# A change to a kernel

A Trainium2 kernel in raw Bass. Each change is traced through the code before it is run; then its result is given, and at the end why.

## The kernel

This version passes the check below. Parts that the changes do not touch are left out, as marked.

~~~python
import math
from contextlib import ExitStack
import concourse.bass as bass
from concourse import mybir
F32 = mybir.dt.float32
F16 = mybir.dt.float16
I32 = mybir.dt.int32
U32 = mybir.dt.uint32
ALU = mybir.AluOpType
ACT = mybir.ActivationFunctionType
X_AXIS = mybir.AxisListType.X
P = 128
# ... lines 13 to 15 left out
def build(nc, x, ctxT, mask, WqT, bq, Wk, bk, Wv, bv, w_routerT, gate_up, down, w_gateT, w_upT, w_downT,
          fm_wT, fm_b, fc_wT, fc_b, centroidsT, expert_biases, Ws_up, Ws_down, W_up, W_down, out):
    TOK, D = x.shape
# ... lines 19 to 21 left out
    KC = D // P
# ... lines 23 to 27 left out
    E1, _, F1 = W_up.shape
# ... lines 29 to 36 left out
    NX1 = 192
    assert NX0 >= E0 - 1 + TOK // P and NX1 >= E1 - 1 + TOK * TOP1 // P
    RING = 8
    GROUPS0, GROUPS1 = COLS0 // RING, NX1 // RING
# ... lines 41 to 48 left out
    AHEAD = 16
    HELD = 24
# ... lines 51 to 53 left out
    with ctx:
# ... lines 55 to 58 left out
        for shared, names in (
# ... lines 60 to 69 left out
            ("query1_psum", ("xn3T_ps", "qf_ps")),
            ("norm3_steps", ("x2", "stats3", "mv3", "var3", "xn3", "x2b")),
            ("norm4_steps", ("x3", "stats4", "mv4", "var4", "xn4")),
            ("router1_steps", ("hs1", "biased", "best1", "rep1", "sel1", "sig_d1", "place1", "sig1")),
            ("weights1_steps", ("w_exp1", "w_sig", "w_sel", "w_sum")),
            ("shares1_steps", ("w_sume", "w_inv")),
            ("keys1_steps", ("key1", "sel_sum1", "slots1", "slot1")),
            ("places1_psum", ("count1_ps", "end1_ps", "expert1_ps", "row1_ps")),
            ("places1_steps", ("count1", "ntiles1", "tiles1", "start1", "began1", "active1", "origin1", "first1", "shift1",
                               "row1", "row_of1", "expert_of1")),
            ("gates1_steps", ("idx_y", "w_col")),
            ("route_psum", ("count_ps", "base_ps", "end_ps", "row_ps")),
            ("route_steps", ("count", "ntiles", "end", "key_all", "key", "slot_i", "hi_i", "hi", "lo_", "lo")),
        ):
            for i, name in enumerate(names):
                STEPS[name] = (shared, i + 1, len(names))
        def tiles0(k):
            return (NX0 - k + RING - 1) // RING
        def turns0(n):
            return RING - 1 if isinstance(n, int) and n == GROUPS0 - 1 else RING
        LATER = {}
        for k in range(RING):
            LATER[f"x1_in{k}"] = (f"rows_out{k}", 16 * tiles0(k))
        for i in range(4):
            LATER[f"sums_in{i}"] = (f"w0_in{i}", 32 * ((NX0 - i + 3) // 4))
        for i, (name, loads) in enumerate((("ctx_in", NB + 6), ("mask_in", 1), ("ffn0_in", 4), ("small1_in", 6))):
# ... lines 96 to 103 stand in the diff
            name = LATER[name][0] if name in LATER else name
            if name not in sems:
                sems[name] = ctx.enter_context(nc.semaphore(name))
            return sems[name]
        def nth(name, n):
            if name in LATER:
                return n + LATER[name][1]
            if name not in STEPS:
# ... lines 112 to 117 stand in the diff
        ident = sb("ident", [P, P])
        tri = sb("tri", [P, P], F16)
        triinc = sb("triinc", [P, P], F16)
        ones16 = sb("ones16", [P, P], F16)
        ones_row = sb("ones_row", [1, P])
        iota16 = sb("iota16", [P, NX1], F16)
        step128 = sb("step128", [P, NT])
        token_id = sb("token_id", [P, NT])
        neg_half = sb("neg_half", [P, NT])
        stats = sb("stats", [P, 6])
        mv_all = sb("mv_all", [P, NT, 2])
        rstd_all = sb("rstd_all", [P, NT])
        mv = sb("mv", [P, 2])
        var_eps = sb("var_eps", [P, 1])
        rstd = sb("rstd", [P, 1])
        stats4 = sb("stats4", [P, 6])
        mv4 = sb("mv4", [P, 2])
        var4 = sb("var4", [P, 1])
        rstd4 = sb("rstd4", [P, 1])
        small = sb("small", [P, 64])
        yg_odd = sb("yg_odd", [P, D])
        rank = sb("rank", [P, NT, E0])
        sel = sb("sel", [P, NT, E1], F16)
        weight = sb("weight", [P, NT, E1])
        sel_sum = sb("sel_sum", [P, E1], F16)
        tiles_of = sb("tiles_of", [P, 6])
        tiles16 = sb("tiles16", [P, 1 + P], F16)
        ended = sb("ended", [P, NX1], F16)
# ... lines 146 to 152 left out
        expert_of = sb("expert_of", [1, NX1], I32)
# ... lines 154 to 158 left out
        pos1 = sb("pos1", [1, NX1])
# ... lines 160 to 162 left out
        row_of = sb("row_of", [1, NX1], I32)
        w_col = sb("w_col", [P, AHEAD])
        idx_y = sb("idx_y", [P, AHEAD], I32)
# ... lines 166 to 184 left out
        R = sb("R", [P, E1 * KC * P + E1 * D])
# ... lines 186 to 217 left out
        msk = r(TPB, S2)
        xn1, xn1T, s0, p0, p0T = r(D), r(KC, P), r(S2), r(2, P), r(2, P)
        xn2, xn2T, xs0 = r(D), r(KC, P), r(D)
        th0, a0, h0 = r(F0), r(F0), r(FC0, P)
        g0, y0 = r(RING, D), r(RING, D)
        x0T, sg0, e0T = r(2, KC, P), r(2, F0), r(2, FC0, P)
        key0 = r(NT, E0)
        head_at = r(HG, SL)
        one_lo0 = r(4 * P // 2).bitcast(F16).rearrange("p (k n) -> p k n", k=4)
        one_hi0 = r(4 * COLS0 // 2).bitcast(F16).rearrange("p (k n) -> p k n", k=4)
        NUP = E1 * KC * F1
        w_up1 = R[:, 0:NUP].rearrange("p (e c f) -> p e c f", e=E1, c=KC)
        w_dn1 = R[:, NUP:NUP + E1 * D].rearrange("p (e d) -> p e d", e=E1)
        LATE = 24
        r = carver(R, NUP + (E1 - LATE) * D)
        prob = r(2, S2 * HG)
        probT, leftT = r(2, HG, P), r(2, P)
        yg_even, xn3, xn3T, qf = r(D), r(D), r(KC, P), r(2, NG, P)
        ofT, oT, inv_wide = r(NG, P), r(NG, P), r(NH, FD)
        th1, hs1T = r(P), r(P)
        q = carver(Q)
        kbd, vb, vl = q(NB, NH, S2), q(NB, NH, FD), q(NB, NH, FD)
        fcw, wsu, wsd, cen = q(NG, D), q(KC, F1), q(D), q(KC, E1)
        fcb, ebb = q(D), q(E1)
        fm2, fmr, fmc, fmk = q(2, P), q(P), q(1), q(1)
        xn4T = q(KC, P)
# ... lines 244 to 250 stand in the diff
        def bank(b):
            return PS[:, b, :]
        x_t = x.rearrange("(t p) d -> p t d", p=P)
        out_t = out.rearrange("(t p) d -> t p d", p=P)
# ... lines 255 to 260 stand in the diff
                body(t)
            body(NT - 1)
        def group_loop(eng, groups, body):
            body(0)
            with eng.Fori(1, groups - 1, 1) as n:
                body(n)
            body(groups - 1)
        def xn4(t):
            return pay[:, t % PAY, 0:D]
        def yg(u):
            return yg_odd[:, :] if u % 2 else yg_even
        def row(ap, t):
            return ap[:, bass.ts(t, 1), :].rearrange("p a d -> p (a d)")
        @block.sync
        def _(sp):
            for b in range(NB):
                sp.dma_start(cT[:, b], chunks(ctxT[b])).then_inc(S("ctx_in"), 16)
            for dst, src in ((wk, Wk), (wq, WqT), (wv, Wv)):
                sp.dma_start(dst, chunks(src)).then_inc(S("ctx_in"), 16)
            sp.dma_start(bkc, bk).then_inc(S("ctx_in"), 16)
            sp.dma_start(bqc, bq).then_inc(S("ctx_in"), 16)
            sp.dma_start(bvb, bv.partition_broadcast(P)).then_inc(S("ctx_in"), 16)
            sp.dma_start(msk, mask.rearrange("(t p) k -> p t k", p=P)).then_inc(S("mask_in"), 16)
            for dst, src in ((wr, w_routerT), (wg, w_gateT), (wu, w_upT), (wd, w_downT)):
                sp.dma_start(dst, chunks(src)).then_inc(S("ffn0_in"), 16)
            for dst, src in ((fcw, fc_wT), (wsu, Ws_up), (cen, centroidsT)):
# ... lines 287 to 303 left out
            def load0(n, k):
# ... lines 305 to 307 left out
                if some(j - WB + 1):
                    sp.wait_ge(S("dn0"), j - WB + 1)
                e = sp.value_load(expert_of[0:1, bass.ts(j, 1)], min_val=0, max_val=E0 - 1)
                gu, dn = expert_w[k % WB]
                sp.dma_start(gu, gate_up[bass.ts(e, 1), :, :].rearrange("a (c p) f -> p (a c) f", p=P)).then_inc(S(f"w0_in{k % WB}"), 16)
                sp.dma_start(dn, down[bass.ts(e, 1), :, :].rearrange("a (c p) f -> p (a c) f", p=P)).then_inc(S(f"w0_in{k % WB}"), 16)
            def out0(n, k):
                sp.wait_ge(S("y0"), n * RING + k + 1)
                sp.dma_start(routed0[bass.ts(n * RING + k, P), :], y0[:, k]).then_inc(S(f"rows_out{k}"), 16)
# ... lines 317 to 326 left out
                out0(GROUPS0 - 1, k)
            sp.wait_ge(S("y0"), NX0)
            for k in range(RING):
                sp.wait_ge(S(f"rows_out{k}"), 16 * tiles0(k))
                sp.wait_ge(S(f"rows_in{k}"), 16 * GROUPS0)
            sp.wait_ge(S("setup1_done"), 1)
            EB = 8
            for i in range(2):
                sp.wait_ge(S(f"yg{i}"), 16)
            for e in range(0, E1, EB):
                for c in range(KC):
                    sp.dma_start(w_up1[:, e:e + EB, c], W_up[e:e + EB, c * P:(c + 1) * P].rearrange("e p f -> p e f")).then_inc(S("w1_in"), 16)
            for e in range(0, E1, EB):
                if e == E1 - LATE:
                    sp.wait_ge(S("o_ps"), NG * NT)
                if e == E1 - EB:
                    sp.wait_ge(S("attention1_done"), 1)
                sp.dma_start(w_dn1[:, e:e + EB], W_down[e:e + EB].rearrange("e f d -> f e d")).then_inc(S("w1_in"), 16)
            sp.wait_ge(S("row_of1"), nth("row_of1", 1))
            for j in range(NX1):
                if j % RING == 0:
                    _, at = nc.values_load_multi_w_load_instructions(row_of[0:1, j:j + RING], engines=(sp.engine,), min_val=0, max_val=E1 * QROWS - P,
                                                                     skip_runtime_bounds_check_because="the row names whole tiles of the regions alone")
                if j == 0:
                    for i in range(PAY):
                        sp.wait_ge(S(f"queued{i}"), 16 * TOP1 * (NT // PAY))
# ... lines 353 to 359 stand in the diff
                sp.wait_ge(S(f"placed{k}"), nth(f"placed{k}", 16 * (NX1 // RING)))
            for t in range(NT):
                if t >= SUMS:
                    sp.wait_ge(S("final"), t - SUMS + 1)
                sp.dma_start(sums1[:, t % SUMS], routed1[DUMPS + t * P * TOP1:DUMPS + (t + 1) * P * TOP1, :].rearrange("(p k) d -> p k d", k=TOP1)).then_inc(S(f"sums_in{t % SUMS}"), 16)
            sp.wait_ge(S("out_stored"), 16 * NT)
        def route_totals(pe, E, L):
            pe.wait_ge(S("sel_total"), L + 1)
            pe.matmul(bank(0)[0:E, 0:1], sel_sum[:, 0:E], ones16[:, 0:1], start=True, stop=True).then_inc(S("count_ps"), 1)
        def route_bases(pe, E, L):
            pe.wait_ge(S("tiles"), 2 * (L + 1))
            pe.matmul(bank(1)[:, 0:E], tiles16[0:E, 1:1 + P], tri[0:E, 0:E], start=True, stop=True).then_inc(S("base_ps"), 1)
            pe.matmul(bank(2)[0:E, 0:1], triinc[0:E, 0:E], tiles16[0:E, 0:1], start=True, stop=True).then_inc(S("end_ps"), 1)
        def route_row(pe, E, NX, L):
            pe.wait_ge(S("ended"), L + 1)
            pe.matmul(bank(3)[0:1, 0:NX], ones16[0:E, 0:1], ended[0:E, 0:NX], start=True, stop=True).then_inc(S("row_ps"), 1)
        def scalar_makes(k, L):
            return L == 1 and k % 2 == 1
        def route_vector(dve, key, one_lo, one_hi, E, NX, per, L):
            n = NT * per
            dve.wait_ge(S("count_ps"), nth("count_ps", L + 1))
            dve.tensor_copy(tiles_of[0:E, 0:1], bank(0)[0:E, 0:1]).then_inc(S("count"), 1)
            dve.wait_ge(S("count"), nth("count", L + 1))
            dve.tensor_scalar(small[0:E, 0:NT], step128[0:E, :], tiles_of[0:E, 0:1], 0.0, ALU.is_lt, ALU.add,
                              accum_out=tiles_of[0:E, 1:2]).then_inc(S("ntiles"), 1)
            dve.wait_ge(S("ntiles"), nth("ntiles", L + 1))
            dve.tensor_copy(tiles16[0:E, 0:1], tiles_of[0:E, 1:2]).then_inc(S("tiles"), 1)
            dve.tensor_scalar(tiles16[0:E, 1:1 + P], ones16[0:E, :], tiles_of[0:E, 1:2], None, ALU.mult).then_inc(S("tiles"), 1)
            dve.wait_ge(S("base_ps"), nth("base_ps", L + 1))
            dve.tensor_scalar(base[:, 0:E], bank(1)[:, 0:E], float(P), 1.0, ALU.mult, ALU.add).then_inc(S("base"), 1)
# ... lines 390 to 396 left out
            dve.tensor_tensor(key, key, sel[:, :, 0:E], ALU.mult).then_inc(S("key"), 1)
# ... lines 398 to 412 left out
            dve.tensor_scalar(slot_lo[:, 0:n], slot_hi[:, 0:n], -float(P), -1.0, ALU.mult, ALU.add).then_inc(S("lo_"), 1)
# ... lines 414 to 416 left out
            def pair4(i, t=None):
                for k in range(4):
# ... lines 419 to 421 left out
                    if not scalar_makes(k, L):
                        dve.tensor_scalar(one_lo[:, k, :], iota16[:, 0:P], slot_lo[:, bass.ts(m, 1)], None, ALU.is_equal).then_inc(S("one_lo"), 1)
                    tok = token_id[:, bass.ts(m if t is None else t, 1)]
                    dve.tensor_scalar(one_hi[:, k, 0:NX], iota16[:, 0:NX], slot_hi[:, bass.ts(m, 1)], tok, ALU.is_equal, ALU.mult).then_inc(S("one_hi"), 1)
# ... lines 426 to 440 left out
        def _(pe):
# ... lines 442 to 466 left out
            def xn1_T(u):
# ... lines 468 to 470 left out
                for c in range(KC):
                    i = pe.transpose(bank(0)[:, c * P:(c + 1) * P], xn1[:, c * P:(c + 1) * P], ident[:, :])
# ... lines 473 to 480 left out
            def probs0_T(u):
# ... lines 482 to 484 left out
                for c in range(2):
                    i = pe.transpose(bank(2)[:, c * P:(c + 1) * P], p0[:, c, :], ident[:, :])
# ... lines 487 to 494 left out
            def xn2_T(u):
# ... lines 496 to 498 left out
                for c in range(KC):
                    i = pe.transpose(bank(4)[:, c * P:(c + 1) * P], xn2[:, c * P:(c + 1) * P], ident[:, :])
# ... lines 501 to 521 left out
            def down0(t, half):
                if half == 0:
                    pe.wait_ge(S("h0"), nth("h0", t + 1))
                    pe.wait_ge(S("rank0"), nth("rank0", t + 1))
                for f in range(half * FC0 // 2, (half + 1) * FC0 // 2):
                    i = pe.matmul(bank(7)[:, 0:D], h0[:, f, :], wd[:, f, :], start=(f == 0), stop=(f == FC0 - 1))
                if half == 1:
# ... lines 529 to 586 left out
            def keep_clock(n, b=3):
                for _ in range(n):
                    pe.matmul(bank(b)[:, 0:P], ident[:, :], ident[:, :], start=True, stop=True)
# ... lines 590 to 607 left out
            def x0_T(n, k):
# ... lines 609 to 611 left out
                if some(j - 1):
                    pe.wait_ge(S("x0T"), j - 1)
                for c in range(KC):
                    i = pe.transpose(bank(4 + p)[:, c * P:(c + 1) * P], g0[:, k, c * P:(c + 1) * P], ident[:, :])
                i.then_inc(S("x0T_ps"), 1)
            def gate_up0(n, k):
# ... lines 618 to 620 left out
                pe.wait_ge(S("x0T"), j + 1)
                if some(j - 1):
                    pe.wait_ge(S("e0T"), j - 1)
                for half in range(2):
                    for f in range(FC0):
                        for c in range(KC):
                            at = half * F0 + f * P
                            i = pe.matmul(bank(2 * half + p)[:, f * P:(f + 1) * P], expert_w[k % WB][0][:, c, at:at + P], x0T[:, p, c, :], start=(c == 0), stop=(c == KC - 1))
                    i.then_inc(S("eg0_ps" if half == 0 else "eu0_ps"), 1)
            def expert_down0(n, k):
                j = n * RING + k
                p = k % 2
                pe.wait_ge(S("e0T"), j + 1)
                if some(j - 1):
                    pe.wait_ge(S("y0"), j - 1)
                for f in range(FC0):
                    i = pe.matmul(bank(6 + p)[:, 0:D], e0T[:, p, f, :], expert_w[k % WB][1][:, f, :], start=(f == 0), stop=(f == FC0 - 1))
                i.then_inc(S("dn0"), 1)
# ... lines 639 to 659 left out
            pe.wait_ge(S("sg0x"), NX0)
            pe.wait_ge(S("x0T"), NX0)
            pe.wait_ge(S("y0"), NX0)
# ... lines 663 to 671 left out
            def xn3_T(u):
# ... lines 673 to 677 left out
                for c in range(KC):
                    i = pe.transpose(bank(5)[:, c * P:(c + 1) * P], xn3[:, c * P:(c + 1) * P], ident[:, :])
# ... lines 680 to 697 left out
            def probs1_T(t, g):
# ... lines 699 to 703 left out
                for h in range(HG):
                    i = pe.transpose(bank(4)[:, h * P:(h + 1) * P], prob[:, p].rearrange("p (k h) -> p h k", h=HG)[:, h, 0:P], ident[:, :])
# ... lines 706 to 712 left out
                pe.transpose(bank(5)[0:SL * HG, 0:P], prob[:, p, P * HG:S2 * HG], ident[:, :]).then_inc(S("leftT_ps"), 1)
# ... lines 714 to 727 left out
            def inv_T(t):
# ... lines 729 to 732 left out
                for g in range(NG):
                    i = pe.transpose(bank(7)[:, g * P:(g + 1) * P], inv_wide[:, HG * g:HG * (g + 1), :].rearrange("p h v -> p (h v)"), ident[:, :])
# ... lines 735 to 740 left out
            def xn4_T(t):
                pe.wait_ge(S("xn4"), nth("xn4", t + 1))
                for c in range(KC):
                    i = pe.transpose(bank(7)[:, c * P:(c + 1) * P], xn4(t)[:, c * P:(c + 1) * P], ident[:, :])
# ... lines 745 to 807 left out
            keep_clock(5)
            shared1(t - 1)
            ranks1(t - 1)
            keep_clock(2)
            inv_T(t)
            keep_clock(4)
            project(t)
            keep_clock(12)
            xn4_T(t)
            keep_clock(2)
            logits1(t)
            keep_clock(8)
            shared1(t)
            ranks1(t)
            keep_clock(4)
            pe.wait_ge(S("sel_total"), 2)
            pe.matmul(bank(0)[0:E1, 0:1], sel_sum[:, 0:E1], ones16[:, 0:1], start=True, stop=True).then_inc(S("count1_ps"), 1)
            keep_clock(2)
            pe.wait_ge(S("tiles1"), nth("tiles1", 1))
            pe.matmul(bank(1)[0:E1, 0:1], triinc[0:E1, 0:E1], tiles16[0:E1, 0:1], start=True, stop=True).then_inc(S("end1_ps"), 1)
            keep_clock(3)
            pe.wait_ge(S("active1"), nth("active1", 1))
            pe.matmul(bank(2)[:, 0:NX1], expert_rep[:, :], active1[0:E1, :], start=True, stop=True).then_inc(S("expert1_ps"), 1)
            pe.wait_ge(S("shift1"), nth("shift1", 1))
            pe.matmul(bank(0)[0:1, 0:NX1], tiles_of[0:E1, 3:4], active1[0:E1, :], start=True, stop=True).then_inc(S("row1_ps"), 1)
            def x1_T(j):
# ... lines 834 to 876 stand in the diff
                n = NT // 4
                if i == 1:
                    act.wait_ge(S("x_in"), 16)
                    act.wait_ge(S("ctx_in"), 16 * (NB + 6))
                act.dma_start(X[:, n * i:n * i + n, :], x_t[:, n * i:n * i + n, :]).then_inc(S("x_in"), 16)
            for b in range(NB):
                for m in range(KC):
                    act.wait_ge(S("qk_ps"), KC * b + m + 1)
                    act.activation(qk[:, b, m, :], bank(4 + 2 * b + m)[:, 0:S2], ACT.Copy, scale=QS).then_inc(S("qk"), 1)
            for b in range(NB):
                act.wait_ge(S("bqk_ps"), b + 1)
                act.activation(bqk[0:1, b, :], bank(b)[0:1, 0:S2], ACT.Copy, scale=QS).then_inc(S("bqk"), 1)
            def xn1_T(u):
                act.wait_ge(S("xn1T_ps"), nth("xn1T_ps", u + 1))
                if some(u):
                    act.wait_ge(S("s0_ps"), nth("s0_ps", u))
                act.activation(xn1T.rearrange("p c n -> p (c n)"), bank(0)[:, 0:D], ACT.Copy).then_inc(S("xn1T"), 1)
            def probs0(u):
                act.wait_ge(S("nm0"), nth("nm0", u + 1))
                if some(u):
                    act.wait_ge(S("p0T_ps"), nth("p0T_ps", u))
                if some(u):
                    act.wait_ge(S("rinv0"), nth("rinv0", u))
                act.activation(p0.rearrange("p c n -> p (c n)")[:, 0:S2], s0, ACT.Exp, bias=nm0[:, :], accum_out=rsum[:, :]).then_inc(S("p0"), 1)
            def probs0_T(u):
# ... lines 902 to 904 left out
                act.activation(p0T.rearrange("p c n -> p (c n)"), bank(2)[:, 0:2 * P], ACT.Copy).then_inc(S("p0T"), 1)
            def xn2_T(u):
# ... lines 907 to 909 left out
                act.activation(xn2T.rearrange("p c n -> p (c n)"), bank(4)[:, 0:D], ACT.Copy).then_inc(S("xn2T"), 1)
            def score0(t):
# ... lines 912 to 914 left out
                act.activation(sg_e[:, 0:1], best[:, 0:1], ACT.Exp, scale=-1.0).then_inc(S("sg0"), 1)
            def gate0(t):
# ... lines 917 to 919 left out
                act.activation(th0, bank(5), ACT.Tanh, scale=0.5).then_inc(S("th0"), 1)
# ... lines 921 to 941 left out
            act.activation(fmc, bank(0)[:, 0:1], ACT.Copy).then_inc(S("fmc"), 1)
# ... lines 943 to 964 left out
            def x0_T(n, k):
                j = n * RING + k
                act.wait_ge(S("x0T_ps"), j + 1)
                if some(j - 1):
                    act.wait_ge(S("eu0_ps"), j - 1)
                act.activation(x0T[:, k % 2].rearrange("p c n -> p (c n)"), bank(4 + k % 2)[:, 0:D], ACT.Copy).then_inc(S("x0T"), 1)
            def silu0(n, k):
                j = n * RING + k
                act.wait_ge(S("eg0_ps"), j + 1)
                if some(j - 1):
                    act.wait_ge(S("e0T"), j - 1)
                act.activation(sg0[:, k % 2], bank(k % 2), ACT.Silu).then_inc(S("sg0x"), 1)
# ... lines 977 to 985 left out
            def xn3_T(u):
# ... lines 987 to 989 left out
                act.activation(xn3T.rearrange("p c n -> p (c n)"), bank(5)[:, 0:D], ACT.Copy).then_inc(S("xn3T"), 1)
# ... lines 991 to 1003 left out
            def probs1_T(t, g):
# ... lines 1005 to 1007 left out
                act.activation(leftT[0:SL * HG, g % 2], bank(5)[0:SL * HG, 0:P], ACT.Copy).then_inc(S("leftT"), 1)
            def xn4_T(t):
                act.wait_ge(S("xn4T_ps"), nth("xn4T_ps", t + 1))
                act.activation(xn4T.rearrange("p c n -> p (c n)"), bank(7)[:, 0:D], ACT.Copy).then_inc(S("xn4T"), 1)
            def oT_out(t):
# ... lines 1013 to 1015 left out
                act.activation(oT.rearrange("p g n -> p (g n)"), bank(6), ACT.Copy).then_inc(S("oT"), 1)
            def logits1(t):
# ... lines 1018 to 1020 left out
                act.activation(th1, bank(7)[:, E1:E1 + P], ACT.Tanh, scale=0.5).then_inc(S("th1"), 1)
                act.activation(row(weight, t), bank(7)[:, 0:E1], ACT.Exp, scale=-1.0).then_inc(S("aff"), 1)
# ... lines 1023 to 1028 left out
                probs1(t, 2)
                if t + 1 < NT:
                    features(t + 1)
                probs1_T(t, 1)
                probs1(t, 3)
                probs1_T(t, 2)
                if t + 1 < NT:
                    probs1(t + 1, 0)
                probs1_T(t, 3)
                if t >= 1:
                    xn4_T(t - 1)
                    logits1(t - 1)
                if t + 1 < NT:
                    probs1(t + 1, 1)
            for b in range(1, NB):
                key_exps(b)
                value_exps(b)
            xn3_T(0)
            features(0)
            for b in range(1, NB):
                left_exps(b)
            probs1(0, 0)
            probs1(0, 1)
            for t in range(NT):
                attention1(t)
            oT_out(NT - 1)
# ... lines 1055 to 1083 stand in the diff
        @block.vector
        def _(dve):
            dve.memset(ones16[:, :], 1.0).then_inc(S("dve_const"), 1)
            dve.memset(ones_row[:, :], 1.0).then_inc(S("dve_const"), 1)
            dve.memset(neg_half[:, :], -0.5).then_inc(S("neg_half"), 1)
            dve.memset(fm2, 0.0).then_inc(S("zeroed"), 1)
            dve.memset(pads[:, :], 0.0).then_inc(S("pads_made"), 1)
            dve.memset(p0, 0.0).then_inc(S("dve_const"), 1)
            dve.memset(v0[:, :, 1, :], 0.0).then_inc(S("dve_const"), 1)
            dve.memset(sel_sum[:, :], 0.0).then_inc(S("dve_const"), 1)
            def stats1(i):
                dve.wait_ge(S("x_in"), 16 if i == 0 else 64)
                part = range(NT // 4 * i, NT // 4 * (i + 1))
                for t in part:
                    dve.bn_stats(weight[:, t, 0:6], X[:, t, :]).then_inc(S("stats1"), 1)
                for t in part:
                    dve.wait_ge(S("stats1"), t + 1)
                    dve.bn_aggr(mv_all[:, t, :], weight[:, t, 0:6]).then_inc(S("mv1"), 1)
                dve.wait_ge(S("mv1"), part[-1] + 1)
                dve.tensor_scalar(rstd_all[:, part[0]:part[-1] + 1], mv_all[:, part[0]:part[-1] + 1, 1], LN_EPS, None, ALU.add).then_inc(S("var1"), 1)
            dve.wait_ge(S("dve_const"), 5)
            dve.wait_ge(S("ctx_in"), 16 * (NB + 6))
            for b in range(NB):
                for m in range(KC):
                    dve.wait_ge(S("kT_ps"), KC * b + m + 1)
                    dve.tensor_scalar(kT[:, b, m, :], bank(2 * b + m)[:, 0:S2], bkc[:, m:m + 1], None, ALU.add).then_inc(S("kT"), 1)
            stats1(0)
            dve.wait_ge(S("rstd1"), 1)
            def norm1(u):
                if some(u):
                    dve.wait_ge(S("xn1T_ps"), nth("xn1T_ps", u))
                dve.tensor_scalar(xn1, row(X, u), row(mv_all, u)[:, 0:1], rstd_all[:, bass.ts(u, 1)], ALU.subtract, ALU.mult).then_inc(S("xn1"), 1)
            def softmax0(u, m):
# ... lines 1117 to 1119 left out
                dve.scalar_tensor_tensor(s0, row(msk, m), MASKED, bank(1)[:, 0:S2], ALU.mult, ALU.add).then_inc(S("s0"), 1)
                dve.wait_ge(S("s0"), nth("s0", u + 1))
                dve.tensor_reduce(nm0[:, :], s0, X_AXIS, ALU.max, negate=True).then_inc(S("nm0"), 1)
            def residual1(u):
# ... lines 1124 to 1127 left out
                dve.scalar_tensor_tensor(row(X, u), bank(3)[:, 0:D], rinv[:, :], row(X, u), ALU.mult, ALU.add).then_inc(S("x1"), 1)
# ... lines 1129 to 1138 left out
            def norm_apply(t, name, dst):
                dve.wait_ge(S("rstd" + name), t + 1)
                dve.tensor_scalar(dst, row(X, t), mv[:, 0:1], rstd[:, :], ALU.subtract, ALU.mult).then_inc(S("xn" + name), 1)
# ... lines 1142 to 1145 left out
            def router0(t):
# ... lines 1147 to 1169 left out
                dve.tensor_scalar(xs0, xn2, sg_d[:, 1:2], None, ALU.mult).then_inc(S("xs0"), 1)
# ... lines 1171 to 1174 left out
            def gated0(t):
                dve.wait_ge(S("th0"), nth("th0", t + 1))
                dve.scalar_tensor_tensor(a0, th0, 1.0, bank(5), ALU.add, ALU.mult).then_inc(S("ha0"), 1)
            def hidden0(t):
# ... lines 1179 to 1182 left out
                dve.scalar_tensor_tensor(h0.rearrange("p c n -> p (c n)"), a0, 0.5, bank(6), ALU.mult, ALU.mult).then_inc(S("h0"), 1)
# ... lines 1184 to 1226 left out
            for a in range(2):
                i = dve.tensor_scalar(fmv[:, a, :, 1, :], fmv[:, a, :, 0, :], -1.0, None, ALU.mult)
            fmrv = fmr[0:1, :].rearrange("p (h s e) -> p h s e", s=2, e=HD)
            dve.tensor_scalar(fmrv[:, :, 1, :], fmrv[:, :, 1, :], -1.0, None, ALU.mult).then_inc(S("fm_row"), 1)
# ... lines 1231 to 1239 left out
            def own_left(b):
                dve.wait_ge(S("vl"), b + 1)
                dve.wait_ge(S("head_of"), 1)
                for h in range(HG):
                    own = vl[0:SL * HG, b, :, :].rearrange("p (g h) v -> p g h v", h=HG)[:, :, h, :]
                    dve.tensor_scalar(own, own, head_of[0:SL * HG, h:h + 1], None, ALU.mult).then_inc(S("vl_own"), 1)
            own_left(0)
            def hidden_x0(n, k):
                j = n * RING + k
                p = k % 2
                dve.wait_ge(S("sg0x"), j + 1)
                dve.wait_ge(S("eu0_ps"), j + 1)
                if some(j - 1):
                    dve.wait_ge(S("dn0"), j - 1)
                dve.tensor_tensor(e0T[:, p].rearrange("p c n -> p (c n)"), sg0[:, p], bank(2 + p), ALU.mult).then_inc(S("e0T"), 1)
            def out_x0(n, k):
                j = n * RING + k
                dve.wait_ge(S("dn0"), j + 1)
                if some(16 * n):
                    dve.wait_ge(S(f"rows_out{k}"), 16 * n)
                dve.tensor_copy(y0[:, k], bank(6 + k % 2)[:, 0:D]).then_inc(S("y0"), 1)
# ... lines 1261 to 1297 left out
            def heads(t):
# ... lines 1299 to 1302 left out
                dve.tensor_tensor(ofT.rearrange("p g n -> p (g n)"), oT.rearrange("p g n -> p (g n)"), bank(7), ALU.mult).then_inc(S("of"), 1)
# ... lines 1304 to 1315 left out
            def norm4(t):
# ... lines 1317 to 1319 left out
                dve.tensor_scalar(xn4(t), row(X, t), mv4[:, 0:1], rstd4[:, :], ALU.subtract, ALU.mult).then_inc(S("xn4"), 1)
            def router1(t):
# ... lines 1322 to 1326 left out
                dve.scalar_tensor_tensor(hs1T, th1, 1.0, bank(7)[:, E1:E1 + P], ALU.add, ALU.mult).then_inc(S("hs1"), 1)
# ... lines 1328 to 1344 left out
            def back_end1(t):
                dve.wait_ge(S("rank1_ps"), nth("rank1_ps", t + 1))
                dve.scalar_tensor_tensor(row(X, t), bank(7)[:, 0:D], 0.5, row(X, t), ALU.mult, ALU.add).then_inc(S("x3s"), 1)
                if some(t):
                    dve.wait_ge(S("slots1"), nth("slots1", t))
                dve.tensor_tensor(keys1[:, :], bank(7)[:, D:D + E1], row(sel, t), ALU.mult).then_inc(S("key1"), 1)
# ... lines 1351 to 1427 left out
            dve.scalar_tensor_tensor(active1[0:E1, :], iota16[0:E1, :], bank(1)[0:E1, 0:1], began1[0:E1, :], ALU.is_lt, ALU.mult).then_inc(S("active1"), 1)
            dve.tensor_tensor(origin, region0[:, :], count, ALU.add).then_inc(S("origin1"), 1)
            step("origin1")
            dve.scalar_tensor_tensor(first, bank(1)[0:E1, 0:1], -float(P), origin, ALU.mult, ALU.add).then_inc(S("first1"), 1)
            step("first1")
            dve.tensor_scalar(shift, first, FAR + P, None, ALU.add).then_inc(S("shift1"), 1)
            step("row1_ps")
            dve.tensor_tensor(row_at[0:1, :], bank(0)[0:1, 0:NX1], pos1[:, :], ALU.add).then_inc(S("row1"), 1)
            step("row1")
            dve.tensor_scalar(row_of[:, :], row_at[0:1, :], 0.0, None, ALU.max).then_inc(S("row_of1"), 1)
            dve.tensor_copy(expert_of[:, :], bank(2)[0:1, 0:NX1]).then_inc(S("expert_of1"), 1)
            step("expert_of1")
            def weight_sum(t):
                dve.tensor_scalar(row(weight, t), row(weight, t), 1.0, None, ALU.add).then_inc(S("w_exp1"), 1)
                dve.wait_ge(S("w_exp1"), nth("w_exp1", t + 1))
                dve.reciprocal(row(weight, t), row(weight, t)).then_inc(S("w_sig"), 1)
                dve.wait_ge(S("w_sig"), nth("w_sig", t + 1))
                dve.tensor_tensor(row(weight, t), row(weight, t), row(sel, t), ALU.mult).then_inc(S("w_sel"), 1)
                dve.wait_ge(S("w_sel"), nth("w_sel", t + 1))
                dve.tensor_reduce(rstd_all[:, t:t + 1], row(weight, t), X_AXIS, ALU.add).then_inc(S("w_sum"), 1)
            def shares():
                dve.wait_ge(S("w_sum"), nth("w_sum", NT))
                dve.tensor_scalar(rstd_all[:, :], rstd_all[:, :], 1e-8, None, ALU.add).then_inc(S("w_sume"), 1)
                dve.wait_ge(S("w_sume"), nth("w_sume", 1))
                dve.reciprocal(rstd_all[:, :], rstd_all[:, :]).then_inc(S("w_inv"), 1)
            def places(j, e):
                k, a = j % RING, j % AHEAD
                dve.wait_ge(S(f"x1_in{k}"), nth(f"x1_in{k}", 16 * (j // RING + 1)))
                if j >= AHEAD:
                    dve.wait_ge(S(f"placed{k}"), nth(f"placed{k}", 16 * (j // RING - 1)))
# ... lines 1458 to 1490 stand in the diff
            dve.wait_ge(S("w_inv"), nth("w_inv", 1))
            for t in range(NT):
                dve.wait_ge(S(f"sums_in{t % SUMS}"), nth(f"sums_in{t % SUMS}", 16 * (t // SUMS + 1)))
                part = sums1[:, t % SUMS]
                for i, k in enumerate((TOP1 // 2, TOP1 // 4, TOP1 // 8)):
                    dve.tensor_tensor(part[:, 0:k], part[:, 0:k], part[:, k:2 * k], ALU.add).then_inc(S("summed"), 1)
                    dve.wait_ge(S("summed"), 3 * t + i + 1)
                dve.scalar_tensor_tensor(X[:, t, :], part[:, 0], rstd_all[:, t:t + 1], X[:, t, :], ALU.mult, ALU.add).then_inc(S("final"), 1)
        @block.gpsimd
        def _(pool):
            pool.memset(ident[:, :], 0.0).then_inc(S("pool_const"), 1)
            pool.memset(tri[:, :], 0.0).then_inc(S("pool_const"), 1)
            pool.memset(triinc[:, :], 0.0).then_inc(S("pool_const"), 1)
            pool.memset(head_at, 0.0).then_inc(S("pool_const"), 1)
            pool.wait_ge(S("pool_const"), 4)
            pool.affine_select(out=head_at, in_=head_at, compare_op=ALU.not_equal, fill=1.0, base=0, pattern=[[-1, HG], [-HG, SL]], channel_multiplier=1).then_inc(S("pool_const"), 1)
            pool.affine_select(out=ident[:, :], in_=ident[:, :], compare_op=ALU.not_equal, fill=1.0, base=0, pattern=[[-1, P]], channel_multiplier=1).then_inc(S("pool_const"), 1)
            pool.affine_select(out=tri[:, :], in_=tri[:, :], compare_op=ALU.is_ge, fill=1.0, base=0, pattern=[[-1, P]], channel_multiplier=1).then_inc(S("pool_const"), 1)
            pool.affine_select(out=triinc[:, :], in_=triinc[:, :], compare_op=ALU.is_gt, fill=1.0, base=0, pattern=[[-1, P]], channel_multiplier=1).then_inc(S("pool_const"), 1)
            pool.iota(iota16[:, :], pattern=[[1, NX1]], base=0, channel_multiplier=0, allow_small_or_imprecise_dtypes=True).then_inc(S("pool_const"), 1)
            pool.iota(step128[:, :], pattern=[[P, NT]], base=0, channel_multiplier=0, allow_small_or_imprecise_dtypes=True).then_inc(S("pool_const"), 1)
            pool.iota(token_id[:, :], pattern=[[P, NT]], base=0, channel_multiplier=1, allow_small_or_imprecise_dtypes=True).then_inc(S("pool_const"), 1)
            pool.wait_ge(S("pool_const"), 11)
            pool.sem_inc(S("consts"), 1)
            pool.memset(key_l[:, :], float(P + 1)).then_inc(S("keys_const"), 1)
            pool.memset(key_r[:, :], 1.0).then_inc(S("keys_const"), 1)
            pool.iota(pos1[:, :], pattern=[[P, NX1]], base=-int(FAR), channel_multiplier=0, allow_small_or_imprecise_dtypes=True).then_inc(S("pool_const1"), 1)
# ... lines 1518 to 1547 left out
            def gathers(i, L, src, dst, before):
                for s in range(2):
                    n = i * 2 + s
                    for k in range(RING):
                        if some(n * 16 + 16 * (before - 1)):
                            pool.wait_ge(S(f"rows_in{k}"), n * 16 + 16 * (before - 1))
                    pool.tensor_copy(idx8[:, s, :], token_of[:, bass.ts(n, RING)]).then_inc(S(f"idx{L}"), 1)
                    pool.wait_ge(S(f"idx{L}"), n + 1)
                    for k in range(RING):
# ... lines 1557 to 1559 left out
                        pool.indirect_dma_start(out=dst[:, k, :], out_offset=None, in_=src,
                                                in_offset=bass.IndirectOffsetOnAxis(ap=idx8[:, s, k:k + 1], axis=0)).then_inc(S(f"rows_in{k}"), 16)
# ... lines 1562 to 1568 left out
            def gather_y0(u):
                if u >= 2:
                    pool.wait_ge(S("x2"), nth("x2", u - 1))
                pool.indirect_dma_start(out=yg(u), out_offset=None, in_=routed0, in_offset=bass.IndirectOffsetOnAxis(ap=slot_i[:, u:u + 1], axis=0)).then_inc(S(f"yg{u % 2}"), 16)
            def queue_rows(t, at, count):
                pool.wait_ge(S("slot1"), nth("slot1", t + 1))
                pool.wait_ge(S("sig1"), nth("sig1", t + 1))
                for k in range(at, at + count):
                    pool.indirect_dma_start(out=queue1, out_offset=bass.IndirectOffsetOnAxis(ap=slot1[:, t * TOP1 + k:t * TOP1 + k + 1], axis=0),
# ... lines 1578 to 1611 left out
            for j in range(NX1):
                k, a = j % RING, j % AHEAD
                pool.wait_ge(S(f"y1_{j % 2}"), nth(f"y1_{j % 2}", j // 2 + 1))
                pool.indirect_dma_start(out=routed1, out_offset=bass.IndirectOffsetOnAxis(ap=idx_y[:, a:a + 1], axis=0),
                                        in_=y1[:, k], in_offset=None).then_inc(S(f"placed{k}"), 16)
# ... lines 1617 to 1649 left out
~~~

## The check

Each version is built for the chip and then run in the instruction-level simulator with its race detector on. The run must end, and the outputs must be finite and agree with the reference within bounds. A version can fail by a data race, a semaphore race, a deadlock, NaN or inf, wrong values, a read of memory that it has not written, or a refusal by the build. The simulator fills memory that was never written with NaN and refuses most reads of bytes that still belong to an earlier tile. The race detector takes semaphore waits and drains, with what follows from them, as order. Queue order serves between TensorE's matmuls and transposes, except in the row-tile case below; on another engine it does not order a compute instruction's write after an earlier compute instruction's read, whatever the distance. It also counts as data races, when nothing orders them, two engines on one PSUM bank and 32-partition quadrant, reads included; two matmuls from different row tiles of one tiling mode into one bank and quadrant; and two Pool instructions in which different Q7 cores both read or both write the same 16 partitions, the cores being counted from each operand's start partition. A wait on an engine's compute instruction covers its earlier compute instructions. Most reads of SBUF or PSUM bytes last written under another tensor's name are refused, padding included.

## Change 1, to the kernel above

~~~diff
--- before.py
+++ after.py
@@ -96,8 +96,7 @@
             LATER[f"sums_in{4 + i}"] = (name, 16 * loads)
         for k in range(RING):
             LATER[f"placed{k}"] = (f"rows_in{k}", 16 * GROUPS0)
-        for name, before in (("x1T_ps", "x0T_ps"), ("x1T", "x0T"), ("up1_ps", "eg0_ps"), ("w_now", "sg0x"), ("h1T", "e0T"),
-                             ("dn1_ps", "dn0"), ("y1_1", "y0")):
+        for name, before in (("x1T", "x0T"), ("w_now", "sg0x"), ("h1T", "e0T"), ("step1", "dn0"), ("y1_1", "y0")):
             LATER[name] = (before, NX0)
         def S(name):
             name = STEPS[name][0] if name in STEPS else name
@@ -112,6 +111,14 @@
                 return n
             _, step, steps = STEPS[name]
             return n * steps + (step - steps)
+        BEHIND = 3
+        DOWNS = 4
+        def step_of_x(j):
+            return 1 if j < BEHIND else j - BEHIND + 2
+        def step_of_up(j):
+            return j + 2
+        def step_of_down(j):
+            return j + BEHIND + 2
         def some(n):
             return not (isinstance(n, int) and n <= 0)
         X = sb("X", [P, NT, D])
@@ -244,7 +251,7 @@
         pay = q(PAY, XW)
         q = carver(Q)
         g1, y1 = q(RING, XW), q(RING, D)
-        x1T, w_now, h1T = q(2, KC, P), q(2, KC, F1), q(4, P)
+        x1T, w_now, h1T = q(BEHIND, KC, P), q(BEHIND, KC, F1), q(4, P)
         active1, began1, row_at = q(NX1), q(NX1), q(NX1)
         sums1 = R[:, 0:SUMS * TOP1 * D].rearrange("p (n k d) -> p n k d", n=SUMS, k=TOP1)
         PS = ctx.enter_context(nc.psum_tensor("PS", [P, 8, BANK], F32))
@@ -255,6 +262,12 @@
         block = ctx.enter_context(nc.Block())
         def chunks(a):
             return a.rearrange("(c p) n -> p c n", p=P)
+        def x1_bank(j):
+            return bank((0, 1, 4)[j % BEHIND])[:, 0:D]
+        def up1_bank(j):
+            return bank((0, 1, 4)[j % BEHIND])[:, D:D + P]
+        def down1_bank(j):
+            return bank((3, 5, 6, 7)[j % DOWNS])[:, 0:D]
         def tile_loop(eng, body):
             body(0)
             with eng.Fori(1, NT - 1, 1) as t:
@@ -353,7 +366,7 @@
                     sp.wait_ge(S("pads_in"), 16 * NT)
                 k = j % RING
                 if j >= RING:
-                    sp.wait_ge(S("x1T_ps"), nth("x1T_ps", j - RING + 1))
+                    sp.wait_ge(S("step1"), nth("step1", step_of_x(j - RING)))
                     sp.wait_ge(S("w_col"), nth("w_col", j - RING + 1))
                 sp.dma_start(g1[:, k, :], queue1[bass.ds(at[k], P), :]).then_inc(S(f"x1_in{k}"), 16)
             for k in range(RING):
@@ -834,43 +847,42 @@
                 k = j % RING
                 pe.wait_ge(S(f"x1_in{k}"), nth(f"x1_in{k}", 16 * (j // RING + 1)))
                 for c in range(KC):
-                    i = pe.transpose(bank(j % 2)[:, c * P:(c + 1) * P], g1[:, k, c * P:(c + 1) * P], ident[:, :])
-                i.then_inc(S("x1T_ps"), 1)
+                    i = pe.transpose(x1_bank(j)[:, c * P:(c + 1) * P], g1[:, k, c * P:(c + 1) * P], ident[:, :])
+                return i
             def experts(at):
                 _, e = nc.values_load_multi_w_load_instructions(expert_of[0:1, at:at + HELD], engines=(pe.engine,), min_val=0, max_val=E1 - 1,
                                                                 skip_runtime_bounds_check_because="the row names experts alone")
                 return list(e)
             def up1(j):
-                p = j % 2
                 pe.wait_ge(S("x1T"), nth("x1T", j + 1))
                 pe.wait_ge(S("w_now"), nth("w_now", j + 1))
-                if j >= 2:
-                    pe.wait_ge(S("h1T"), nth("h1T", j - 1))
                 for c in range(KC):
-                    i = pe.matmul(bank(2 + p)[:, 0:P], w_now[:, p, c, :], x1T[:, p, c, :], start=(c == 0), stop=(c == KC - 1))
-                i.then_inc(S("up1_ps"), 1)
+                    pe.matmul(up1_bank(j), w_now[:, j % BEHIND, c, :], x1T[:, j % BEHIND, c, :], start=(c == 0), stop=(c == KC - 1))
             def down1(j, e):
                 pe.wait_ge(S("h1T"), nth("h1T", j + 1))
-                if j >= 2:
-                    pe.wait_ge(S(f"y1_{j % 2}"), nth(f"y1_{j % 2}", j // 2))
-                pe.matmul(bank(6 + j % 2)[:, 0:D], h1T[:, j % 4, :], w_dn1[:, bass.ts(e, 1), :], start=True, stop=True).then_inc(S("dn1_ps"), 1)
+                if j >= DOWNS:
+                    b = j - DOWNS
+                    pe.wait_ge(S(f"y1_{b % 2}"), nth(f"y1_{b % 2}", b // 2 + 1))
+                return pe.matmul(down1_bank(j), h1T[:, j % 4, :], w_dn1[:, bass.ts(e, 1), :], start=True, stop=True)
             pe.wait_ge(S("expert_of1"), nth("expert_of1", 1))
             e = experts(0)
             keep_clock(6)
             pe.wait_ge(S(f"queued{PAY - 1}"), 16 * TOP1 * (NT // PAY))
             keep_clock(5)
-            x1_T(0)
-            x1_T(1)
+            for j in range(BEHIND):
+                i = x1_T(j)
+            i.then_inc(S("step1"), 1)
             pe.wait_ge(S("w1_in"), 16 * (E1 // 8) * (KC + 1))
-            for j in range(NX1 + 2):
+            for j in range(NX1 + BEHIND):
                 if j % HELD == HELD - 1 and j + 1 < NX1:
                     e += experts(j + 1)
                 if j < NX1:
                     up1(j)
-                if j + 2 < NX1:
-                    x1_T(j + 2)
-                if j >= 2:
-                    down1(j - 2, e[j - 2])
+                if j + BEHIND < NX1:
+                    i = x1_T(j + BEHIND)
+                if j >= BEHIND:
+                    i = down1(j - BEHIND, e[j - BEHIND])
+                i.then_inc(S("step1"), 1)
         @block.scalar
         def _(act):
             for i in range(4):
@@ -1055,29 +1067,27 @@
             xn4_T(NT - 1)
             logits1(NT - 1)
             def x1_T(j):
-                act.wait_ge(S("x1T_ps"), nth("x1T_ps", j + 1))
-                act.activation(x1T[:, j % 2].rearrange("p c n -> p (c n)"), bank(j % 2)[:, 0:D], ACT.Copy).then_inc(S("x1T"), 1)
+                act.wait_ge(S("step1"), nth("step1", step_of_x(j)))
+                act.activation(x1T[:, j % BEHIND].rearrange("p c n -> p (c n)"), x1_bank(j)[:, 0:D], ACT.Copy).then_inc(S("x1T"), 1)
             def silu1(j):
-                act.wait_ge(S("up1_ps"), nth("up1_ps", j + 1))
-                if j >= 4:
-                    act.wait_ge(S("dn1_ps"), nth("dn1_ps", j - 3))
-                act.activation(h1T[:, j % 4, :], bank(2 + j % 2)[:, 0:P], ACT.Silu).then_inc(S("h1T"), 1)
+                act.wait_ge(S("step1"), nth("step1", step_of_up(j)))
+                act.activation(h1T[:, j % 4, :], up1_bank(j), ACT.Silu).then_inc(S("h1T"), 1)
             def out_x1(j):
                 k = j % RING
-                act.wait_ge(S("dn1_ps"), nth("dn1_ps", j + 1))
+                act.wait_ge(S("step1"), nth("step1", step_of_down(j)))
                 act.wait_ge(S("w_col"), nth("w_col", j + 1))
                 if j >= RING:
                     act.wait_ge(S(f"placed{k}"), nth(f"placed{k}", 16 * (j // RING)))
-                act.activation(y1[:, k], bank(6 + j % 2)[:, 0:D], ACT.Copy, scale=w_col[:, j % AHEAD:j % AHEAD + 1]).then_inc(S("y1_0"), 1)
-            x1_T(0)
-            x1_T(1)
-            for j in range(NX1 + 2):
+                act.activation(y1[:, k], down1_bank(j), ACT.Copy, scale=w_col[:, j % AHEAD:j % AHEAD + 1]).then_inc(S("y1_0"), 1)
+            for j in range(BEHIND):
+                x1_T(j)
+            for j in range(NX1 + BEHIND):
                 if j < NX1:
                     silu1(j)
-                if j + 2 < NX1:
-                    x1_T(j + 2)
-                if j >= 2 and j % 2 == 0:
-                    out_x1(j - 2)
+                if j + BEHIND < NX1:
+                    x1_T(j + BEHIND)
+                if j >= BEHIND and (j - BEHIND) % 2 == 0:
+                    out_x1(j - BEHIND)
             for t in range(NT):
                 act.wait_ge(S("final"), t + 1)
                 act.dma_start(out_t[t], X[:, t, :]).then_inc(S("out_stored"), 16)
@@ -1458,33 +1468,34 @@
                 dve.tensor_scalar(idx_y[:, a:a + 1], g1[:, k, bass.ds(e + (D + E1), 1)].bitcast(I32), dump_at[:, k:k + 1], None, ALU.max).then_inc(S("idx_y"), 1)
                 dve.tensor_copy(w_col[:, a:a + 1], g1[:, k, bass.ds(e + D, 1)]).then_inc(S("w_col"), 1)
             def weights_up(j, e):
-                if j >= 2:
-                    dve.wait_ge(S("up1_ps"), nth("up1_ps", j - 1))
-                dve.tensor_copy(w_now[:, j % 2].rearrange("p c f -> p (c f)"),
+                if j >= BEHIND:
+                    dve.wait_ge(S("step1"), nth("step1", step_of_up(j - BEHIND)))
+                dve.tensor_copy(w_now[:, j % BEHIND].rearrange("p c f -> p (c f)"),
                                 w_up1[:, bass.ts(e, 1)].rearrange("p o c f -> p (o c f)")).then_inc(S("w_now"), 1)
             def out_x1(j):
                 k = j % RING
-                dve.wait_ge(S("dn1_ps"), nth("dn1_ps", j + 1))
+                dve.wait_ge(S("step1"), nth("step1", step_of_down(j)))
                 if j >= RING:
                     dve.wait_ge(S(f"placed{k}"), nth(f"placed{k}", 16 * (j // RING)))
                 dve.wait_ge(S("w_col"), nth("w_col", j + 1))
-                dve.tensor_scalar(y1[:, k], bank(6 + j % 2)[:, 0:D], w_col[:, j % AHEAD:j % AHEAD + 1], None, ALU.mult).then_inc(S("y1_1"), 1)
+                dve.tensor_scalar(y1[:, k], down1_bank(j), w_col[:, j % AHEAD:j % AHEAD + 1], None, ALU.mult).then_inc(S("y1_1"), 1)
             def experts(at):
                 _, e = nc.values_load_multi_w_load_instructions(expert_of[0:1, at:at + HELD], engines=(dve.engine,), min_val=0, max_val=E1 - 1,
                                                                 skip_runtime_bounds_check_because="the row names experts alone")
                 return list(e)
             e = experts(0)
             dve.wait_ge(S("w1_in"), 16 * (E1 // 8) * (KC + 1))
-            weights_up(0, e[0])
-            for j in range(NX1 + 3):
+            for j in range(BEHIND - 1):
+                weights_up(j, e[j])
+            for j in range(NX1 + BEHIND + 1):
+                if j % HELD == HELD - BEHIND + 1 and j + BEHIND - 1 < NX1:
+                    e += experts(j + BEHIND - 1)
+                if j + BEHIND - 1 < NX1:
+                    weights_up(j + BEHIND - 1, e[j + BEHIND - 1])
+                if j > BEHIND and (j - BEHIND - 1) % 2 == 1:
+                    out_x1(j - BEHIND - 1)
                 if j < NX1:
-                    places(j, e[j % HELD])
-                    if j % HELD == HELD - 1 and j + 1 < NX1:
-                        e = experts(j + 1)
-                if j + 1 < NX1:
-                    weights_up(j + 1, e[(j + 1) % HELD])
-                if j >= 3 and j % 2 == 0:
-                    out_x1(j - 3)
+                    places(j, e[j])
                 if j % 10 == 9 and j // 10 < NT:
                     weight_sum(j // 10)
             shares()
~~~

### Trace

1. Hunks in order.
- `LATER`: drops `x1T_ps`, `up1_ps`, `dn1_ps`; adds `step1` on `dn0`, offset `NX0`.
- Helpers: `BEHIND = 3`, `DOWNS = 4`, `step_of_x/up/down`.
- `x1T`, `w_now`: three slots each in Q.
- `x1_bank` and `up1_bank` share banks 0, 1, 4 (columns `0:D`, `D:D + P`); `down1_bank` uses 3, 5, 6, 7.
- SP: the `g1` reload waits on `step1`.
- PE: one `step1` increment per trip; the `h1T` wait leaves `up1`; `down1` waits on `y1` of j-4.
- ACT: all waits for PE's work are on `step1`; the `dn1_ps` wait leaves `silu1`.
- DVE: `weights_up` two ahead, `places(j)` last, `e` accumulated.

2. Counting `step1`. The prologue gives 1; PE trip j gives j+2; trips run 0..194.
- Trip j issues `up1(j)`, `x1_T(j+3)`, `down1(j-3)`.
- `step_of_up(j) = j+2` is trip j; `step_of_x(j) = j-1` is trip j-3; `step_of_down(j) = j+5` is trip j+3. All three match.
- Trips 0..2 increment on the transpose of x(j+3); trips 3..194 on `down1`. No instruction gets two increments.
- The largest wait is `step_of_down(191) = 196 = 194+2`, reached.
- The increment sits on the trip's last PE instruction, and a wait on it covers earlier ones. The Trainium skill, "TensorE: Matmul & The Clock Gate", states matmuls complete in program order.
- `dn0` has one incrementer, PE, `NX0` times, as under `dn1_ps` before; the offset holds.

3. Sizes. `bank(2)[:, 0:2 * P]` and `bank(7)[:, D:D + E1]` are in the passing code; `TPB`, `D` are not printed. `bank(4 + 2 * b + m)` with b < NB, m < KC and `bank(2 * b + m)` imply KC ≤ 2, so D ≤ 256. `D + P` ≤ 384 fits 512 columns. The Q growth is 256+256 elements or so; Q's size is left out, but these tiles are carved after a fresh `carver(Q)`, with total not formable.

4. Shared bank, trip j. `up1(j)` writes `D:D+P` of bank j%3, then `x1_T(j+3)` writes `0:D` of the same bank. Does the transpose destroy the up result? The Trainium skill, "PSUM — Partial Sum Buffer", states a first matmul clears written-bits, not data. The up group is closed before the transposes; trip j+3's group opens with `start=(c == 0)`. Values stay intact.

5. PE writes against ACT reads on bank j%3. ACT reads it in `silu1(j)` and `x1_T(j+3)`, both in ACT trip j, both waiting `step1 >= j+2`, so after all PE writes of trip j. The next PE write is `up1(j+3)`, behind `pe.wait_ge(S("x1T"), nth("x1T", j + 1))` for index j+3: the ACT copy `x1_T(j+3)`, which follows `silu1(j)` on ACT and so covers it. This replaces the removed `h1T` wait. Trip 0: prologue copies wait `step1 >= 1`; `up1(0)` waits x1T ≥ 1, `up1(1)` ≥ 2, `up1(2)` ≥ 3, each on its own bank. Tail: j=191 needs copy x(191) from ACT trip 188, after `silu1(188)`, same bank 4. Ordered at every trip.

6. `x1T` slot j%3. ACT copy x(j+3) overwrites the slot read by `up1(j)`; its wait j+2 covers `up1(j)`. `w_now` slot: `weights_up(j)` waits `step_of_up(j - BEHIND)`, the last reader `up1(j-3)`. Both closed.

7. `h1T` slot j%4. `silu1(j)` overwrites what `down1(j-4)` read in PE trip j-1, value j+1 ≤ j+2. Covered by the single wait. `down1(j)` keeps its `h1T` wait.

8. Down banks. `down1(j)` reuses the bank read by `out_x1(j-4)`. Even b on ACT increments `y1_0`, odd on DVE `y1_1`; count b//2+1: j=4 waits y1_0 ≥ 1, j=5 y1_1 ≥ 1, j=191 b=187, count 94. Each bank has one reader engine. ACT covers indices 0,2..190 (trips 3..193); DVE indices 1..191 (trips 5..195 of `range(196)`). All 192 tiles are written.

9. First use of banks. Banks 0, 1 prologue as before. Bank 4 was read by DVE in `probs1_T`, bank 5 by ACT's `leftT`/`xn3T` copies, before `xn4_T(NT-1)` on ACT; PE's `logits1(t)` consumes `xn4T`, and `shared1` follows the DVE step on `th1`, so those reads precede. Bank 3 had only `keep_clock` PE writes after the last `attention1`; ACT's `probs1` and DVE's `softmax1` read it there, before the first `down1`, and the printed route reads of layer 0 lie far earlier. Banks 0/1 columns `D:D+P`: DVE reads of bank 0 and 1 precede `expert_of1`, which PE waits on. Bank 2's read is that same instruction.

10. Third slots shift `h1T`, `active1`, `began1`, `row_at` in Q. These alias earlier attention data; the earlier layout is partly left out. `active1` is written before `pay` is known drained (queued waits come later), so a shift onto `pay` would matter. The shift is upward by about 256+KC·F1 elements beyond `g1`, `y1` (8·XW + 8·D), further from the start; the `pay` offset depends on unprinted sizes. This cannot be decided from the printed lines.

11. DVE `e`. `experts(0)` gives 0..23. Condition `j % 24 == 22`: j=22 loads 24..47, just before `weights_up(24)`; last j=166 loads 168..191; j=190 fails `192 < 192`. `places(j, e[j])` at j=23 uses an older block, two values live beyond a load; PE already holds this pattern with `e[j - 2]`. Register room is not printed; at most 26 values are live.

12. `places` moved after `out_x1`. `out_x1(j-4)` in DVE trip j needs w_col of j-4, made in trip j-4 and waited on. `places(j)` overwrites slot j%16 behind `placed{k} >= 16*(j//8-1)`: scatter j-16, which followed `out_x1(j-16)`, the `w_col` reader. Pool's scatter j waits only on `y1`; `out_x1(j)` waited w_col ≥ j+1, issued after `idx_y` on DVE, so covered.

13. Deadlock. PE trip j needs x1_in(j+3), whose load waits w_col ≥ j-4 (`places(j-5)`) and step j-6; w_now(j) from DVE trip j-2; `y1` of j-7 (DVE trip j-3 or ACT trip j-4); h1T(j-3). DVE trip j needs step j+1 (PE trip j-1) for both `weights_up(j+2)` and `out_x1(j-4)`; placed of j-12; x1_in(j). ACT trip j needs PE trip j, w_col of j-3 (DVE trip j-3), placed j-11. Every dependency points to an earlier trip. Start: `weights_up(0)`, `(1)`, `(2)` carry no step wait. No cycle.

14. `g1` reload: slot k's readers are transposes x(j-8), covered by `step_of_x(j - RING)`, and `places(j-8)`, covered by w_col. j=8: step 1.

15. Weighing. No unordered access, miscount or cycle shows in the printed lines. The riskiest new access is `up1(j+3)` writing the bank that `silu1(j)` read, closed by the `x1T` wait of step 5. Remaining doubt: Q space, shifted aliases, DVE registers. Forecast: a pass.

Verdict before the run: it passes the check (chance of passing: 77 in 100).

### Result

The version passed the check. It also gave the right result on a Trainium2 chip.

## Why change 1 passed

A near version failed with a data race:

~~~text
PsumBankConflict: PSUM bank conflict (core 0): Activation READ(PS) and the earlier PE WRITE(PS) both use PSUM bank 2, partitions 0-31, and nothing orders them: the earlier instruction is PE instruction #2713 and engine Activation is only synchronized with PE instructions through #2707.
Prior Instruction I-5984 :  PE Matmult out=[dt.float32@PS_set+1152:[[4096, 128], [1, 128]]] in=[dt.float32@Q_set+5760:[[11264, 128], [1, 128]], dt.float32@Q_set+6528:[[11264, 128], [1, 128]]] start_tensor_calc=False stop_tensor_calc=True tile_size=(128, 128) tile_position=(0, 0) 
[cut]
~~~

From that version to this one:

~~~diff
--- before.py
+++ after.py
@@ -113,4 +113,5 @@
             return n * steps + (step - steps)
         BEHIND = 3
+        DOWNS = 4
         def step_of_x(j):
             return 1 if j < BEHIND else j - BEHIND + 2
@@ -263,10 +264,9 @@
             return a.rearrange("(c p) n -> p c n", p=P)
         def x1_bank(j):
-            return bank((0, 1, 4)[j % BEHIND])
+            return bank((0, 1, 4)[j % BEHIND])[:, 0:D]
         def up1_bank(j):
-            half = j // 2 % 2
-            return bank(2 + j % 2)[:, half * P:(half + 1) * P]
+            return bank((0, 1, 4)[j % BEHIND])[:, D:D + P]
         def down1_bank(j):
-            return bank(5 + j % BEHIND)[:, 0:D]
+            return bank((3, 5, 6, 7)[j % DOWNS])[:, 0:D]
         def tile_loop(eng, body):
             body(0)
@@ -861,6 +861,6 @@
             def down1(j, e):
                 pe.wait_ge(S("h1T"), nth("h1T", j + 1))
-                if j >= BEHIND:
-                    b = j - BEHIND
+                if j >= DOWNS:
+                    b = j - DOWNS
                     pe.wait_ge(S(f"y1_{b % 2}"), nth(f"y1_{b % 2}", b // 2 + 1))
                 return pe.matmul(down1_bank(j), h1T[:, j % 4, :], w_dn1[:, bass.ts(e, 1), :], start=True, stop=True)
~~~

The tightest spot is the PSUM bank holding the up result. PE increments `step1` once a trip and keeps no `h1T` wait in `up1`.

In the near version `up1_bank(j)` was `bank(2 + j % 2)` with alternating halves. So `up1(0)` and `up1(2)` both used bank 2, at columns 0:128 and 128:256. The message names a PE matmul at `PS_set+1152` = 2·512 + 128 elements, columns 128:256 of bank 2, against an Activation read: `up1(2)` against `silu1(0)`. The operands lie 6528 − 5760 = 768 = 3·KC·128 elements apart, which fits KC = 2, and the six PE instructions after #2707 are then trip 1's four and the two of `up1(2)`. The only waits in `up1(2)` are on `x1T` and `w_now`, count 3, and `x1T` reaches 3 in ACT's prologue, before `silu1(0)`.

The deciding rule is the check's, and the Trainium skill's "PSUM — Partial Sum Buffer" states it too: two engines on one bank and quadrant collide even at disjoint columns.

Here `up1_bank(j)` is `bank((0, 1, 4)[j % BEHIND])[:, D:D + P]`. The next PE write to that bank after trip j's is `up1(j+3)`, behind `pe.wait_ge(S("x1T"), nth("x1T", j + 1))`, count j+4. That copy, `x1_T(j+3)`, follows `silu1(j)` on ACT and covers it. Both ACT reads wait for `step1` at j+2, after trip j's writes. Before the change, the `h1T` wait in `up1` guarded banks 2 and 3.

The trace in hindsight. Step 5 decided it: the `x1T` wait replaces the removed `h1T` wait.

- Step 3: "`bank(2 * b + m)` imply KC ≤ 2" does not follow, since with NB = 1 `bank(4 + 2 * b + m)` allows KC up to 4; D is not printed, though the operand offsets in the message fit KC = 2.
- Step 10 is right that the four tiles it names shift by D + KC·F1, but it leaves out `w_now`, which itself moves by D in Q.
- Step 13: "Every dependency points to an earlier trip" is too strong. ACT trip j waits for PE trip j; there is no cycle because PE trip j needs only earlier ACT trips.

Steps 3, 9, 10 and 11 rested on left-out lines (D, bank readers, Q layout, registers). The run settles Q space, aliases and DVE registers: it built, passed, and was right on a chip.

To carry over. When a raw Bass pipeline folds its PE semaphores into one per-trip count and packs results into shared PSUM banks, follow each bank, not each column range. Every PE write must be ordered, as by a wait that covers it, behind the other engine's last read of that bank and quadrant, checked from the first trips, where prologue increments can already meet the wait.
